# A change to a kernel

A Trainium2 kernel in Tile for eight cores. Each change is traced through the code before it is run; then its result is given, and at the end why.

## The inputs

From the reference program:

~~~python
kernel_name = 'mk_flamingo_gated_d1_seqx_r4_b375f2'
~~~

The reference program's inputs, by name, type and shape, before any split over the cores:

~~~text
x: bfloat16 [4, 512, 512]
ctx_1024: bfloat16 [4, 512, 256]
g_xattn: bfloat16 [1]
g_ffn: bfloat16 [1]
L0_xattn_in_proj_w: bfloat16 [512, 256]
L0_xattn_conv_w: bfloat16 [512, 4]
L0_xattn_conv_b: bfloat16 [512]
L0_xattn_x_proj_w: bfloat16 [48, 512]
L0_xattn_dt_proj_w: bfloat16 [512, 16]
L0_xattn_dt_proj_b: bfloat16 [512]
L0_xattn_A_log: bfloat16 [512, 16]
L0_xattn_D: bfloat16 [512]
L0_ffn_W1: bfloat16 [7, 512, 512]
L0_ffn_Wg: bfloat16 [7, 512, 512]
L0_ffn_W2: bfloat16 [7, 512, 512]
L0_ffn_Ws1: bfloat16 [512, 512]
L0_ffn_Wsg: bfloat16 [512, 512]
L0_ffn_Ws2: bfloat16 [512, 512]
L0_ffn_gate_w: bfloat16 [512, 7]
L0_ffn_gate_b: bfloat16 [7]
L0_ffn_biases: bfloat16 [7]
~~~

## The kernel

This version passes the check below. Parts that the changes do not touch are left out, as marked.

~~~python
import concourse.bass as bass
from concourse import mybir
from concourse.masks import make_identity
from concourse.kernels.custom_comms.mesh import tile_mesh_alltoall_device, tile_mesh_allgather_device
BF = mybir.dt.bfloat16
F32 = mybir.dt.float32
U32 = mybir.dt.uint32
I32 = mybir.dt.int32
ACT = mybir.ActivationFunctionType
ALU = mybir.AluOpType
AX = mybir.AxisListType
GROUPS = [list(range(8))]
B, L, DX, DM, NS, DR = 4, 512, 512, 256, 16, 16
NE = 7
CHUNKS = [(0, 256), (256, 256)]
# ... lines 16 to 19 left out
        "L0_xattn_dt_proj_w": ("core_a", None),
        "L0_xattn_dt_proj_b": ("core_a",),
        "L0_xattn_A_log": ("core_a", None),
        "L0_xattn_D": ("core_a",),
    }
def kernel(tc, ins, outs):
    nc = tc.nc
    out = outs[0]
    V, S, G, T = nc.vector, nc.scalar, nc.gpsimd, nc.tensor
    from contextlib import ExitStack
    with ExitStack() as es:
        const = es.enter_context(tc.sbuf_pool(name="const", bufs=1))
        work = es.enter_context(tc.sbuf_pool(name="work", bufs=2))
        dram = es.enter_context(tc.tile_pool(name="dram", bufs=1, space=bass.MemoryType.DRAM))
        psm = es.enter_context(tc.psum_pool(name="psm", bufs=1))
        ssm_sb = tc.sbuf_pool(name="ssm_sb", bufs=1)
        sp = ssm_sb.__enter__()
        S.preload_act_table_set("exp_and_others")
        order = tc.manual_schedule()
        order.__enter__()
        ctx_sb = sp.tile([128, 4, DM], BF, name="ctx_sb")
        w_sb = sp.tile([128, 2, 2, DM], BF, name="w_sb")
        nc.sync.dma_start(out=w_sb[:], in_=ins["L0_xattn_in_proj_w"][:, :].rearrange("(h p t) d -> p h t d", h=2, t=2))
        S.dma_start(out=ctx_sb[:], in_=ins["ctx_1024"][0].rearrange("(t p) d -> p t d", p=128))
        cw_bf = sp.tile([128, 2, 2, 4], BF, name="cw_bf")
        nc.sync.dma_start(out=cw_bf[:], in_=ins["L0_xattn_conv_w"][:, :].rearrange("(h p t) k -> p h t k", h=2, t=2))
        xp_sb = sp.tile([48, 512], BF, name="xp_sb")
        S.dma_start(out=xp_sb[:], in_=ins["L0_xattn_x_proj_w"][:, :])
        cb_row = sp.tile([128, 512], BF, name="cb_row")
        G.memset(cb_row[:], 0.0)
        nc.sync.dma_start(out=cb_row[0:1, :], in_=ins["L0_xattn_conv_b"][:].unsqueeze(0))
        dtw_sb = sp.tile([128, 2, DR], BF, name="dtw_sb")
        S.dma_start(out=dtw_sb[:], in_=ins["L0_xattn_dt_proj_w"][:, :].rearrange("(p t) r -> p t r", t=2))
        dtwT = sp.tile([DR + 1, 128, 2], BF, name="dtwT")
        nc.sync.dma_start(out=dtwT[DR:DR + 1, :, :].rearrange("o p t -> o (p t)"), in_=ins["L0_xattn_dt_proj_b"][:].unsqueeze(0))
        alog = sp.tile([128, 2, NS], BF, name="alog")
        S.dma_start(out=alog[:], in_=ins["L0_xattn_A_log"][:, :].rearrange("(p t) r -> p t r", t=2))
        bias_bc = const.tile([128, 8], BF, name="bias_bc")
        V.memset(bias_bc[:], -1e30)
        ident = const.tile([128, 128], BF, name="ident")
        make_identity(nc, ident[:])
        pidx_i = const.tile([128, 1], I32, name="pidx_i")
# ... lines 62 to 64 left out
        G.dma_start(out=bias_bc[:, 0:NE], in_=ins["L0_ffn_biases"][:].unsqueeze(0).broadcast_to([128, NE]))
        g_bf = const.tile([128, 2], BF, name="g_bf")
        G.dma_start(out=g_bf[:, 0:1], in_=ins["g_xattn"][:].unsqueeze(0).broadcast_to([128, 1]))
        G.dma_start(out=g_bf[:, 1:2], in_=ins["g_ffn"][:].unsqueeze(0).broadcast_to([128, 1]))
        D_bf = sp.tile([128, 2], BF, name="D_bf")
        G.dma_start(out=D_bf[:], in_=ins["L0_xattn_D"][:].rearrange("(p t) -> p t", t=2))
        gb_col = const.tile([NE, 1], BF, name="gb_col")
        G.dma_start(out=gb_col[:], in_=ins["L0_ffn_gate_b"][:].unsqueeze(1))
        gw_sb = sp.tile([128, 4, NE], BF, name="gw_sb")
        G.dma_start(out=gw_sb[:], in_=ins["L0_ffn_gate_w"][:, :].rearrange("(k p) e -> p k e", p=128))
        xflat = ins["x"][:, :, :].rearrange("b l d -> (b l) d")
        z_sb = sp.tile([128, 2, 512], BF, name="z_sb")
        nc.sync.dma_start(out=z_sb[:], in_=xflat[bass.ds((pid % 4) * 512 + (pid // 4) * 256, 256), :].rearrange("(p t) d -> p t d", t=2))
        xt_sb = []
        for c, (l0, Lc) in enumerate(CHUNKS):
# ... lines 80 to 84 left out
        w1s, wgs, w2s = [None] * 8, [None] * 8, [None] * 8
# ... lines 86 to 93 left out
        def load_all_weights():
# ... lines 95 to 97 left out
        ssm_ps = tc.psum_pool(name="ssm_ps", bufs=1)
        sps = ssm_ps.__enter__()
        def misc(shape, name, dt=F32, bufs=2):
            return psm.tile(shape, dt, name=name, tag="misc", bufs=bufs)
        mhalf = const.tile([128, 1], F32, name="mhalf")
        V.memset(mhalf[:], -0.5)
        halves = sp.tile([128, 256], BF, name="halves")
        G.memset(halves[:], 0.5)
        xpad = sp.tile([128, 4, 3 + 512], BF, name="xpad")
        V.memset(xpad[:, :, 0:3], 0.0)
        pidx = const.tile([128, 1], F32, name="pidx")
        V.tensor_copy(pidx[:], pidx_i[:])
        I4 = sp.tile([128, 128, 4], BF, name="I4")
        V.tensor_copy(I4[:], ident[:].unsqueeze(2).broadcast_to([128, 128, 4]))
        I16 = sp.tile([128, 128, NS], BF, name="I16")
        G.tensor_copy(I16[:], ident[:].unsqueeze(2).broadcast_to([128, 128, NS]))
        dtlo = []
        for c, (l0, Lc) in enumerate(CHUNKS):
# ... lines 116 to 121 stand in the diff
        for i in range(20):
            T.matmul(wps[:], warm[:], warm[:], start=True, stop=True)
        V.tensor_scalar(cw_bf[:], cw_bf[:], 0.5, None, op0=ALU.mult)
        diagcw = sp.tile([128, 4, 128, 4], BF, name="diagcw", tag="diag", bufs=1)
        def mk_diag(e):
            V.tensor_tensor(diagcw[:, e], I4[:], cw_bf[:, e // 2, e % 2, :].unsqueeze(1).broadcast_to([128, 128, 4]), op=ALU.mult)
        mk_diag(0)
        WT = sp.tile([128, 2, 4, 128], BF, name="WT")
        ctxT = sp.tile([128, 2, 512], BF, name="ctxT")
        for dk in range(2):
            pt = sps.tile([128, 4, 128], BF, name="ptw", tag="dbu", bufs=2)
            for e in range(4):
                T.transpose(pt[:, e, :], w_sb[:, e // 2, e % 2, dk * 128:(dk + 1) * 128], ident[:])
            (S.copy if dk else V.tensor_copy)(WT[:, dk], pt[:])
        for hl_ in range(2):
            pt = misc([128, 2, 2, 128], "pt", BF)
            for q in range(2):
                lt = hl_ * 2 + q
                for dk in range(2):
                    T.transpose(pt[:, dk, q, :], ctx_sb[:, lt, dk * 128:(dk + 1) * 128], ident[:])
# ... lines 142 to 150 stand in the diff
            xips[c, ep] = xp2
        def in_proj_ev(c, ep, cp):
            l0, Lc = CHUNKS[c]
            cp(xpad[:, ep * 2:ep * 2 + 2, 3 + l0:3 + l0 + Lc], xips[c, ep][:])
        zst, zrs = [], []
        def z_stats(t):
            st = work.tile([128, 6], F32, name="st")
# ... lines 158 to 171 stand in the diff
            xc = misc([128, 2, Lc], "xc")
            for q in range(2):
                e = ep * 2 + q
                for k in range(4):
                    T.matmul(xc[:, q, :], diagcw[:, e, :, k], xpad[:, e, l0 + k:l0 + k + Lc], start=(k == 0), stop=False)
                T.matmul(xc[:, q, :], cb_row[:, bass.ds((e // 2) * 256 + e % 2, 128, step=2)], halves[:, 0:Lc], start=False, stop=True)
            xcs[c, ep] = xc
        def conv_th(c, ep):
            xc = xcs[c, ep]
            th = work.tile([128, 2, CHUNKS[c][1]], BF, name="th")
            S.activation(th[:], xc[:], ACT.Tanh)
            xcs[c, ep] = xc, th
        def conv_u(c, ep):
            xc, th = xcs[c, ep]
            V.scalar_tensor_tensor(u[c][:, ep * 2:ep * 2 + 2, :], th[:], 1.0, xc[:], op0=ALU.add, op1=ALU.mult)
        for ep in range(2):
            in_proj_mm(0, ep)
            in_proj_ev(0, ep, S.copy if ep else V.tensor_copy)
        xpT = sp.tile([128, 4, 48], BF, name="xpT")
        xq = sps.tile([128, 4, 48], BF, name="xq", tag="y", bufs=1)
        for e in range(4):
            T.transpose(xq[:, e, :], xp_sb[:, bass.ds((e // 2) * 256 + e % 2, 128, step=2)], ident[0:48, 0:48])
        mk_diag(1)
        conv_mm(0, 0)
        An = sp.tile([128, 2, NS], F32, name="An")
        S.activation(An[:], alog[:], ACT.Exp)
        tg = const.tile([128, 2], F32, name="tg")
        S.activation(tg[:], g_bf[:], ACT.Tanh)
        conv_th(0, 0)
        mk_diag(2)
        mk_diag(3)
        conv_mm(0, 1)
        conv_th(0, 1)
        S.preload_act_table_set("natural_log_exp_and_others")
        V.tensor_copy(xpT[:], xq[:])
# ... lines 207 to 222 stand in the diff
        def xproj_mm(c):
            l0, Lc = CHUNKS[c]
            xd = misc([48, Lc], "xd")
            for e in range(4):
                T.matmul(xd[:], xpT[:, e, :], u[c][:, e, :], start=(e == 0), stop=(e == 3))
            nq = Lc // 128
            bt = misc([128, nq, NS], "bt")
            for q in range(nq):
                for e in range(4):
# ... lines 232 to 238 stand in the diff
            cb_t = sp.tile([128, NS // 2, Lc], BF, name=f"cbc{c}_{i}", tag=f"cbc{(2 * c + i) % 3}", bufs=1)
            nc.sync.dma_start(out=cb_t[:], in_=crows[c][i * 8:(i + 1) * 8, :].unsqueeze(0).broadcast_to([128, NS // 2, Lc]))
            cbc[c].append(cb_t)
        def xproj_bc(c):
            l0, Lc = CHUNKS[c]
            nq = Lc // 128
            bt_sb = sp.tile([128, nq, NS], BF, name=f"BT{c}")
            S.copy(bt_sb[:], bts[c][:])
            BT.append(bt_sb)
            crow = sp.tile([48, Lc], BF, name=f"crow{c}")
            S.copy(crow[32:48, :], xds[c][32:48, :])
            crow_d = dram.tile([NS, Lc], BF, name=f"crow_d{c}")
            nc.sync.dma_start(out=crow_d[:], in_=crow[32:48, :])
            crows.append(crow_d)
            cbc.append([])
            for i in range(2 if c == 0 else 1):
                load_c(c, i)
        def own_u(c):
            o = sp.tile([128, 2, CHUNKS[c][1]], BF, name=f"uo{c}")
            V.tensor_copy(o[:], u[c][:, bass.ds(half_v * 2, 2), :])
            uo.append(o)
        delta, du, duT, dps, xms = [], [], [], [], []
        def dt_mm(c):
            l0, Lc = CHUNKS[c]
            dp = misc([128, 2, Lc], "dp")
            dps.append(dp)
            for t in range(2):
                T.matmul(dp[:, t, :], dtwT[:, :, t], dtlo[c][:], start=True, stop=True)
        def dt_clamp(c):
            l0, Lc = CHUNKS[c]
# ... lines 269 to 285 stand in the diff
        def duT_mm(c, t):
            nq = CHUNKS[c][1] // 128
            tp = misc([128, nq, 128], "tp", BF)
            for q in range(nq):
                T.transpose(tp[:, q, :], du[c][:, t, q * 128:(q + 1) * 128], ident[:])
            tps_[c, t] = tp
        def duT_ev(c, t, cp):
            cp(duT[c][:, :, t, :], tps_[c, t][:])
        def mk_a0(c):
            for t in range(2):
                a = sp.tile([128, NS], BF, name=f"a0_{c}_{t}")
                S.activation(a[:], An[:, t, :], ACT.Exp, scale=delta[c][:, t, 0:1])
                a0[c, t] = a
        db = []
        def alloc_db(c):
            db.append([sp.tile([128, 128, NS], BF, name=f"db{c}_{q}", **(dict(tag="diag", bufs=1) if (c, q) == (1, 0) else {})) for q in range(CHUNKS[c][1] // 128)])
        alloc_db(0)
        def mk_db(c, q, n0, n1, eng):
            eng.tensor_tensor(db[c][q][:, :, n0:n1], I16[:, :, n0:n1], BT[c][:, q, n0:n1].unsqueeze(1).broadcast_to([128, 128, n1 - n0]), op=ALU.mult)
        xproj_mm(0)
        V.tensor_scalar(An[:], An[:], -1.0, None, op0=ALU.mult)
        tgh = const.tile([128, 2], F32, name="tgh")
        V.tensor_scalar(tgh[:], tg[:], 0.5, None, op0=ALU.mult)
        xproj_dtlo(0)
        dt_mm(0)
# ... lines 311 to 321 stand in the diff
        duT_mm(0, 0)
# ... lines 323 to 335 stand in the diff
            S.activation(zt[:], zns[t][:], ACT.Tanh, scale=0.5)
# ... lines 337 to 361 stand in the diff
            for kt in range(4):
                T.transpose(gq[:, kt, :], gw_sb[:, kt, :], ident[:])
            gT = sp.tile([NE, 4, 128], BF, name="gT")
            S.copy(gT[:], gq[:])
            gp = misc([128, 4, NE], "gp")
            for kt in range(4):
                T.matmul(gp[:, kt, :], gT[:, kt, :], sel8[0:NE, 0:NE], start=True, stop=True)
            S.copy(gwp[:], gp[:])
        a0h = {}
        GN = 4
        NG = NS // GN
        groups = [(c, t, g) for c in range(len(CHUNKS)) for t in range(2) for g in range(NG)]
        dAs, pbs, hs, hcs, ys, sends, recvs = {}, {}, {}, {}, {}, {}, {}
# ... lines 375 to 382 stand in the diff
        def mk_dBu(i):
            c, t, g = groups[i]
            Lc = CHUNKS[c][1]
            nq, per_bank = Lc // 128, 512 // Lc
            pb = sps.tile([128, GN, Lc], F32, name="pb", tag="dbu", bufs=2)
            for j in range(GN // per_bank):
                n0 = g * GN + j * per_bank
                js = slice(j * per_bank, (j + 1) * per_bank)
                for q in range(nq):
                    T.matmul(pb[:, js, q * 128:(q + 1) * 128], duT[c][:, q, t, :], db[c][q][:, :, n0:n0 + per_bank].rearrange("p l n -> p n l"),
                             start=(q == 0), stop=(q == nq - 1 and not c), skip_group_check=True)
                if c:
                    T.matmul(pb[:, js, 0:1], ident[:], a0h[c, t][:, n0:n0 + per_bank].unsqueeze(2), start=False, stop=True, skip_group_check=True)
            pbs[i] = pb
        def scan(i):
            c, t, g = groups[i]
            h = sp.tile([128, GN, CHUNKS[c][1]], BF, name="h", bufs=6)
            V.tensor_tensor_scan(h[:].rearrange("p a b -> p (a b)"), dAs[i][:].rearrange("p a b -> p (a b)"),
                                 pbs[i][:].rearrange("p a b -> p (a b)"), 0.0, op0=ALU.mult, op1=ALU.add)
            hs[i] = h
        def mk_hc(i):
# ... lines 404 to 410 stand in the diff
            gs = slice(g * GN, (g + 1) * GN)
            if (c + 1, t) not in a0h:
                a0h[c + 1, t] = const.tile([128, NS], BF, name=f"a0h{c}_{t}")
            G.tensor_tensor(a0h[c + 1, t][:, gs], a0[c + 1, t][:, gs], hs[i][:, :, CHUNKS[c][1] - 1], op=ALU.mult)
        def mk_y(i):
            c, t, g = groups[i]
            Lc = CHUNKS[c][1]
            if g == 0:
                ys[c, t] = sps.tile([128, Lc], F32, name="y", tag="y", bufs=1)
                T.matmul(ys[c, t][:], diagD[:, t, :], uo[c][:, t, :], start=True, stop=False)
            for j in range(GN):
                T.matmul(ys[c, t][:], ident[:], hcs[i][:, j, :], start=False, stop=(g == NG - 1 and j == GN - 1))
        def mk_send(c, t):
            l0, Lc = CHUNKS[c]
            if t == 0:
                sends[c] = const.tile([128, 8, 2, Lc // 8], BF, name=f"send{c}")
            V.scalar_tensor_tensor(sends[c][:, :, t, :], ys[c, t][:].rearrange("p (s l) -> p s l", s=8), tgh[:, 0:1],
# ... lines 428 to 432 left out
        x1s, xnT, wbc, outp = {}, {}, {}, {}
        def route_steps(c):
            l0, Lc = CHUNKS[c]
            n = Lc // 8
            tk = 4 * n
            st_ = {}
            def r0():
                recv = recvs[c]
                rv = work.tile([128, 2, 2, 4, n], BF, name="rv")
                for h in range(2):
                    V.tensor_copy(rv[:, h], recv[:, h * 4:(h + 1) * 4].rearrange("p b t l -> p t b l"))
                xp_ = misc([tk, 512], "x1p")
                T.matmul(xp_[:], ident[0:tk, 0:tk], xt_sb[c][:], start=True, stop=False, skip_group_check=True)
                for kt in range(4):
                    T.matmul(xp_[:, bass.ds((kt // 2) * 256 + kt % 2, 128, step=2)], rv[:, kt // 2, kt % 2].rearrange("p b l -> p (b l)"), ident[:], start=False, stop=(kt == 3), skip_group_check=True)
                st_["xp"] = xp_
            def r1():
                st = work.tile([tk, 6], F32, name="st2")
                V.bn_stats(st[:], st_["xp"][:])
                x1 = const.tile([tk, 512], F32, name=f"x1{c}")
                S.copy(x1[:], st_["xp"][:])
                x1s[c] = x1
                st_["st"] = st
            def r2():
                mv = work.tile([tk, 2], F32, name="mv2")
                V.bn_aggr(mv[:], st_["st"][:])
                ve = work.tile([tk, 1], F32, name="ve")
                V.tensor_scalar(ve[:], mv[:, 1:2], 1e-5, None, op0=ALU.add)
# ... lines 461 to 469 stand in the diff
                st_["xnp"] = xnp
# ... lines 471 to 476 stand in the diff
                T.matmul(lg[:], gb_col[:].broadcast_to([NE, tk]), sel8[0:NE, 0:NE], start=False, stop=True)
                xnT[c] = xn
                st_["lg"] = lg
            def r5():
                lg = st_["lg"]
                mx = work.tile([tk, 1], F32, name="mx")
                V.tensor_reduce(mx[:], lg[:], axis=AX.X, op=ALU.max, negate=True)
                pe = work.tile([tk, 8], F32, name="pe")
                G.memset(pe[:], 0.0)
                ps_ = work.tile([tk, 1], F32, name="psx")
                S.activation(pe[:, 0:NE], lg[:], ACT.Exp, bias=mx[:], accum_out=ps_[:])
                st_["pe"], st_["ps"] = pe, ps_
            def r6():
                pe = st_["pe"]
                rp = work.tile([tk, 1], F32, name="rp")
                V.reciprocal(rp[:], st_["ps"][:])
                bi = work.tile([tk, 8], F32, name="bi")
                V.scalar_tensor_tensor(bi[:], pe[:], rp[:], bsort[0:tk, :], op0=ALU.mult, op1=ALU.add)
                b8 = work.tile([tk, 8], F32, name="b8")
                V.max(b8[:], bi[:])
                wm = work.tile([tk, 8], F32, name="wm")
                ws = work.tile([tk, 1], F32, name="ws")
                V.scalar_tensor_tensor(wm[:], bi[:], b8[:, 2:3], pe[:], op0=ALU.is_ge, op1=ALU.mult, accum_out=ws[:])
# ... lines 500 to 513 stand in the diff
                else:
                    outp[c] = sps.tile([tk, 512], F32, name=f"outp{c}", tag="y", bufs=1)
            return [r0, r1, r2, r3, r4, r5, r6]
# ... lines 517 to 533 stand in the diff
            S.activation(th[:], hpss[c, s][:, 0], ACT.Tanh, scale=0.5)
            ths[c, s] = th
        def ex_dve(c, s):
            tk = CHUNKS[c][1] // 2
            sl = const.tile([128, 4, tk], BF, name="esl", tag="esl", bufs=2)
            V.scalar_tensor_tensor(sl[:], ths[c, s][:], 1.0, hpss[c, s][:, 0], op0=ALU.add, op1=ALU.mult)
            hid = const.tile([128, 4, tk], BF, name="hid", tag="hid", bufs=2)
            V.tensor_tensor(hid[:], sl[:], hpss[c, s][:, 1], op=ALU.mult)
            hids[c, s] = hid
        def ex_w2(c, s, first):
            for ht in range(4):
                T.matmul(outp[c][:], hids[c, s][:, ht, :], w2s[s][:, ht, :], start=(first and ht == 0), stop=False, skip_group_check=True)
        def finish(c, tail):
# ... lines 547 to 589 stand in the diff
            if 0 <= i + LB < n_g and i + LB >= 0:
# ... lines 591 to 599 stand in the diff
                c, t, g = groups[k]
                if g == NG - 1:
# ... lines 602 to 623 stand in the diff
        def optional(c, s):
            if s >= NE:
                return
            with tc.If(nact > s):
                ex_xw(c, s, V)
                ex_mm(c, s)
                ex_act(c, s)
                ex_dve(c, s)
                ex_w2(c, s, False)
                optional(c, s + 1)
        with tc.sbuf_pool(name="tail_sb", bufs=1) as tail:
            nact_s = nc.sync.value_load(nact_i[0:1, 0:1], min_val=3, max_val=7)
            for s in range(NR, NE):
                load_routed(s, tail, cond=nact_s > s, bounds_check="skip_entire_dma")
# ... lines 638 to 653 stand in the diff
        ssm_ps.__exit__(None, None, None)
~~~

## The check

Each version is built for the chip and then run in the instruction-level simulator with its race detector on. The run must end, and the outputs must be finite and agree with the reference within bounds. A version can fail by a data race, a semaphore race, a deadlock, NaN or inf, wrong values, a read of memory that it has not written, or a refusal by the build. The simulator fills memory that was never written with NaN and refuses most reads of bytes that still belong to an earlier tile. Tile gives a tile its slot at its first write; tiles of one tag take their slots in the order in which the code first writes them, while other ready work may be reordered; a deadlock over slots is found when the kernel is built. The race detector takes semaphore waits and drains, with what follows from them, as order. Queue order serves between TensorE's matmuls and transposes, except in the row-tile case below; on another engine it does not order a compute instruction's write after an earlier compute instruction's read, whatever the distance. It also counts as data races, when nothing orders them, two engines on one PSUM bank and 32-partition quadrant, reads included; two matmuls from different row tiles of one tiling mode into one bank and quadrant; and two Pool instructions in which different Q7 cores both read or both write the same 16 partitions, the cores being counted from each operand's start partition. A wait on an engine's compute instruction covers its earlier compute instructions. Most reads of SBUF or PSUM bytes last written under another tensor's name are refused, padding included.

## Change 1, to the kernel above

~~~diff
--- before.py
+++ after.py
@@ -116,6 +116,16 @@
             dl = sp.tile([DR + 1, Lc], BF, name=f"dtlo{c}")
             G.memset(dl[:], 1.0)
             dtlo.append(dl)
+        dA_bufs = []
+        for i in range(5):
+            d = sp.tile([128, 4, 256], F32, name=f"dA{i}")
+            G.memset(d[:, :, 0:1], 0.0)
+            dA_bufs.append(d)
+        diagD = sp.tile([128, 2, 128], BF, name="diagD")
+        Dv = sp.tile([128, 2], F32, name="Dv")
+        G.tensor_copy(Dv[:], D_bf[:])
+        for t in range(2):
+            G.tensor_scalar(diagD[:, t, :], ident[:], Dv[:, t:t + 1], None, op0=ALU.mult)
         warm = sp.tile([128, 128], BF, name="warm")
         V.memset(warm[:], 0.0)
         wps = misc([128, 128], "wps")
@@ -142,9 +152,9 @@
             (S.copy if hl_ else V.tensor_copy)(ctxT[:, :, hl_ * 256:hl_ * 256 + 256], pt[:].rearrange("p a b c -> p a (b c)"))
         u = [sp.tile([128, 4, Lc], BF, name=f"u{c}") for c, (l0, Lc) in enumerate(CHUNKS)]
         xips = {}
-        def in_proj_mm(c, ep):
-            l0, Lc = CHUNKS[c]
-            xp2 = sps.tile([128, 2, Lc], F32, name="xip", tag="dbu", bufs=2)
+        def in_proj_mm(c, ep, **kw):
+            l0, Lc = CHUNKS[c]
+            xp2 = sps.tile([128, 2, Lc], F32, name="xip", **(kw or dict(tag="dbu", bufs=2)))
             for q in range(2):
                 for dk in range(2):
                     T.matmul(xp2[:, q, :], WT[:, dk, ep * 2 + q, :], ctxT[:, dk, l0:l0 + Lc], start=(dk == 0), stop=(dk == 1))
@@ -158,14 +168,25 @@
             V.bn_stats(st[:], z_sb[:, t, :])
             zst.append(st)
         def z_rstd():
+            mvs, ves = [], []
             for t in range(2):
-                mv = work.tile([128, 2], F32, name="mv")
-                V.bn_aggr(mv[:], zst[t][:])
-                ve = work.tile([128, 1], F32, name="zve")
-                V.tensor_scalar(ve[:], mv[:, 1:2], 1e-5, None, op0=ALU.add)
+                mvs.append(work.tile([128, 2], F32, name="mv"))
+                ves.append(work.tile([128, 1], F32, name="zve"))
+            for t in range(2):
+                V.bn_aggr(mvs[t][:], zst[t][:])
+            V.max(bsort[:], bias_bc[:])
+            for t in range(2):
+                V.tensor_scalar(ves[t][:], mvs[t][:, 1:2], 1e-5, None, op0=ALU.add)
+            for t in range(2):
                 rs = work.tile([128, 1], F32, name="rs")
-                G.tensor_tensor(rs[:], ve[:], mhalf[:], op=ALU.pow)
-                zrs.append((mv, rs))
+                G.tensor_tensor(rs[:], ves[t][:], mhalf[:], op=ALU.pow)
+                zrs.append((mvs[t], rs))
+            V.max_index(bidx[:], bsort[:], bias_bc[:])
+            V.tensor_scalar(thr[:], bsort[:, 2:3], -1.001, None, op0=ALU.add)
+            V.tensor_copy(bidx_f[:], bidx[:])
+            V.tensor_scalar(cand[:], bsort[:], thr[:], 0.0, op0=ALU.is_ge, op1=ALU.add, accum_out=nact_f[:])
+            V.tensor_scalar(sel8[:], bidx_f[0:8, :], pidx[0:8, :], None, op0=ALU.is_equal)
+            V.tensor_copy(nact_i[:], nact_f[:])
         xcs = {}
         def conv_mm(c, ep):
             l0, Lc = CHUNKS[c]
@@ -207,16 +228,22 @@
         dq = sps.tile([DR, 2, 128], BF, name="dq", tag="y", bufs=1)
         for t in range(2):
             T.transpose(dq[:, t, :], dtw_sb[:, t, :], ident[:])
-        for ep in range(2):
-            in_proj_mm(1, ep)
+        in_proj_mm(1, 0)
+        in_proj_ev(1, 0, S.copy)
         z_stats(0)
         conv_u(0, 0)
+        V.tensor_copy(dtwT[0:DR, :, :].rearrange("r p t -> r t p"), dq[:])
+        in_proj_mm(1, 1, tag="y", bufs=1)
         z_stats(1)
-        V.tensor_copy(dtwT[0:DR, :, :].rearrange("r p t -> r t p"), dq[:])
         conv_u(0, 1)
-        z_rstd()
         bsort = const.tile([128, 8], BF, name="bsort")
         bidx = const.tile([128, 8], U32, name="bidx")
+        thr = const.tile([128, 1], F32, name="thr")
+        cand = const.tile([128, 8], F32, name="cand")
+        nact_f = const.tile([128, 1], F32, name="nact_f")
+        nact_i = const.tile([128, 1], I32, name="nact_i")
+        bidx_f = const.tile([128, 8], F32, name="bidx_f")
+        sel8 = const.tile([8, 8], BF, name="sel8")
         uo, cbc, BT = [], [], []
         a0 = {}
         xds, bts = {}, {}
@@ -232,7 +259,7 @@
                     T.matmul(bt[:, q, :], u[c][:, e, q * 128:(q + 1) * 128], xpT[:, e, 16:32], start=(e == 0), stop=(e == 3))
             xds[c], bts[c] = xd, bt
         def xproj_dtlo(c):
-            V.tensor_copy(dtlo[c][0:DR, :], xds[c][0:DR, :])
+            (S.copy if c else V.tensor_copy)(dtlo[c][0:DR, :], xds[c][0:DR, :])
         crows = []
         def load_c(c, i):
             Lc = CHUNKS[c][1]
@@ -269,17 +296,15 @@
             xm = sp.tile([128, 2, Lc], F32, name=f"delta{c}")
             xms.append(xm)
             delta.append(xm)
-            for t in range(2):
-                V.tensor_scalar(xm[:, t, :], dps[c][:, t, :], 30.0, None, op0=ALU.min)
             du.append(sp.tile([128, 2, Lc], BF, name=f"du{c}"))
             duT.append(sp.tile([128, Lc // 128, 2, 128], BF, name=f"duT{c}"))
         def soft_act(c):
             for t in range(2):
-                S.activation(xms[c][:, t, :], xms[c][:, t, :], ACT.Exp)
-            for t in range(2):
+                S.activation(xms[c][:, t, :], dps[c][:, t, :], ACT.Abs)
+                S.activation(xms[c][:, t, :], xms[c][:, t, :], ACT.Exp, scale=-1.0)
                 S.activation(xms[c][:, t, :], xms[c][:, t, :], ACT.Ln, bias=1.0)
         def soft_max(c, t):
-            V.tensor_tensor(delta[c][:, t, :], dps[c][:, t, :], xms[c][:, t, :], op=ALU.max)
+            V.scalar_tensor_tensor(delta[c][:, t, :], dps[c][:, t, :], 0.0, xms[c][:, t, :], op0=ALU.max, op1=ALU.add)
         def mk_du(c, t, eng):
             eng.tensor_tensor(du[c][:, t, :], delta[c][:, t, :], uo[c][:, t, :], op=ALU.mult)
         tps_ = {}
@@ -311,11 +336,10 @@
         xproj_bc(0)
         own_u(0)
         dt_clamp(0)
-        in_proj_ev(1, 0, S.copy)
+        z_rstd()
         for g in range(4):
             mk_db(0, 1, 4 * g, 4 * g + 4, G)
         mk_db(0, 0, 0, 4, V)
-        in_proj_ev(1, 1, V.tensor_copy)
         soft_act(0)
         soft_max(0, 0)
         mk_du(0, 0, V)
@@ -323,13 +347,14 @@
         soft_max(0, 1)
         duT_ev(0, 0, V.tensor_copy)
         mk_du(0, 1, V)
-        duT_mm(0, 1)
         sz = sp.tile([128, 2, 512], BF, name="sz")
         zns, zts = [], []
         def sz_norm(t):
             mv, rs = zrs[t]
+            nb = work.tile([128, 1], F32, name="nb")
+            V.scalar_tensor_tensor(nb[:], mv[:, 0:1], -1.0, rs[:], op0=ALU.mult, op1=ALU.mult)
             zn = work.tile([128, 512], BF, name="zn")
-            V.tensor_scalar(zn[:], z_sb[:, t, :], mv[:, 0:1], rs[:], op0=ALU.subtract, op1=ALU.mult)
+            S.activation(zn[:], z_sb[:, t, :], ACT.Identity, scale=rs[:], bias=nb[:])
             zns.append(zn)
         def sz_th(t):
             zt = work.tile([128, 512], BF, name="zt")
@@ -337,25 +362,6 @@
             zts.append(zt)
         def sz_mul(t):
             V.scalar_tensor_tensor(sz[:, t, :], zts[t][:], 1.0, zns[t][:], op0=ALU.add, op1=ALU.mult)
-        diagD = sp.tile([128, 2, 128], BF, name="diagD")
-        def make_route_consts():
-            Dv = const.tile([128, 2], F32, name="Dv")
-            G.tensor_copy(Dv[:], D_bf[:])
-            for t in range(2):
-                G.tensor_scalar(diagD[:, t, :], ident[:], Dv[:, t:t + 1], None, op0=ALU.mult)
-        make_route_consts()
-        thr = const.tile([128, 1], F32, name="thr")
-        cand = const.tile([128, 8], F32, name="cand")
-        nact_f = const.tile([128, 1], F32, name="nact_f")
-        nact_i = const.tile([128, 1], I32, name="nact_i")
-        bidx_f = const.tile([128, 8], F32, name="bidx_f")
-        sel8 = const.tile([8, 8], BF, name="sel8")
-        def make_order():
-            V.tensor_scalar(thr[:], bsort[:, 2:3], -1.001, None, op0=ALU.add)
-            V.tensor_scalar(cand[:], bsort[:], thr[:], 0.0, op0=ALU.is_ge, op1=ALU.add, accum_out=nact_f[:])
-            V.tensor_copy(nact_i[:], nact_f[:])
-            V.tensor_copy(bidx_f[:], bidx[:])
-            V.tensor_scalar(sel8[:], bidx_f[0:8, :], pidx[0:8, :], None, op0=ALU.is_equal)
         gwp = const.tile([128, 4, NE], BF, name="gwp")
         def make_gate():
             gq = misc([NE, 4, 128], "gq", BF)
@@ -375,8 +381,7 @@
         def mk_dA(i):
             c, t, g = groups[i]
             Lc = CHUNKS[c][1]
-            dA = sp.tile([128, GN, Lc], F32, name="dA", bufs=5)
-            G.memset(dA[:, :, 0:1], 0.0)
+            dA = dA_bufs[i % 5]
             for j in range(GN):
                 S.activation(dA[:, j, 1:Lc], delta[c][:, t, 1:Lc], ACT.Exp, scale=An[:, t, g * GN + j:g * GN + j + 1])
             dAs[i] = dA
@@ -404,7 +409,7 @@
             c, t, g = groups[i]
             gs = slice(g * GN, (g + 1) * GN)
             hc = sp.tile([128, GN, CHUNKS[c][1]], BF, name="hc", bufs=3)
-            G.tensor_tensor(hc[:], hs[i][:], cbc[c][g * GN // 8][:, (g * GN) % 8:(g * GN) % 8 + GN, :], op=ALU.mult)
+            (V if i == len(groups) - 1 else G).tensor_tensor(hc[:], hs[i][:], cbc[c][g * GN // 8][:, (g * GN) % 8:(g * GN) % 8 + GN, :], op=ALU.mult)
             hcs[i] = hc
         def carry(i):
             c, t, g = groups[i]
@@ -461,9 +466,14 @@
                 r = work.tile([tk, 1], F32, name="r")
                 G.tensor_tensor(r[:], ve[:], mhalf[0:tk, 0:1], op=ALU.pow)
                 st_["mv"], st_["r"] = mv, r
-            def r3():
-                xr = work.tile([tk, 512], BF, name="xr")
-                V.tensor_scalar(xr[:], x1s[c][:], st_["mv"][:, 0:1], st_["r"][:], op0=ALU.subtract, op1=ALU.mult)
+            def r3(part=None):
+                if part is not True:
+                    xr = work.tile([tk, 512], BF, name="xr")
+                    V.tensor_scalar(xr[:], x1s[c][:], st_["mv"][:, 0:1], st_["r"][:], op0=ALU.subtract, op1=ALU.mult)
+                    st_["xr"] = xr
+                    if part is False:
+                        return
+                xr = st_["xr"]
                 xnp = misc([128, 4, tk], "xnp", BF)
                 for kt in range(4):
                     T.transpose(xnp[:, kt, :], xr[:, kt * 128:(kt + 1) * 128], ident[0:tk, 0:tk])
@@ -471,6 +481,9 @@
             def r4():
                 xn = const.tile([128, 4, tk], BF, name=f"xnT{c}")
                 S.copy(xn[:], st_["xnp"][:])
+                xw = const.tile([128, 4, tk], BF, name="xw", tag="xw", bufs=3)
+                S.activation(xw[:], st_["xnp"][:], ACT.Copy, scale=tgh[:, 1:2])
+                xws[c, 7] = xw
                 lg = misc([tk, NE], "lg")
                 for kt in range(4):
                     T.matmul(lg[:], xn[:, kt, :], gwp[:, kt, :], start=(kt == 0), stop=False)
@@ -500,14 +513,13 @@
                 V.reciprocal(ws[:], ws[:])
                 wf = work.tile([tk, 8], BF, name="wf")
                 V.tensor_scalar(wf[:], wm[:], ws[:], tgh[0:tk, 1:2], op0=ALU.mult, op1=ALU.mult)
-                V.tensor_copy(wf[:, 7:8], tgh[0:tk, 1:2])
                 wb = const.tile([128, 8, tk], BF, name=f"wbc{c}")
-                for q in (1, 0):
+                for q in (0, 1):
                     wbp = misc([128, 4, tk], "wbp")
-                    for j in range(4):
+                    for j in range(4 - q):
                         s = q * 4 + j
                         T.matmul(wbp[:, j, :], wf[:, s:s + 1].broadcast_to([tk, 128]), ident[0:tk, 0:tk], start=True, stop=True)
-                    S.copy(wb[:, q * 4:(q + 1) * 4, :], wbp[:])
+                    S.copy(wb[:, q * 4:q * 4 + 4 - q, :], wbp[:, 0:4 - q, :])
                 wbc[c] = wb
                 if c == 0:
                     outp[c] = psm.tile([tk, 512], F32, name=f"outp{c}", tag=f"outp{c}", bufs=1)
@@ -517,17 +529,19 @@
         xws, hpss, ths, hids = {}, {}, {}, {}
         def ex_xw(c, s, eng):
             tk = CHUNKS[c][1] // 2
-            xw = const.tile([128, 4, tk], BF, name="xw", tag="xw", bufs=2)
+            xw = const.tile([128, 4, tk], BF, name="xw", tag="xw", bufs=3)
             eng.tensor_tensor(xw[:], xnT[c][:], wbc[c][:, s, :].unsqueeze(1).broadcast_to([128, 4, tk]), op=ALU.mult)
             xws[c, s] = xw
-        def ex_mm(c, s):
+        def ex_mm(c, s, i=None):
             tk = CHUNKS[c][1] // 2
-            hps = sps.tile([128, 2, 4, tk], F32, name="hps", tag="dbu", bufs=2)
-            for i, (w, xx) in enumerate(((w1s, xnT[c]), (wgs, xws[c, s]))):
+            if not i:
+                hpss[c, s] = sps.tile([128, 2, 4, tk], F32, name="hps", tag="dbu", bufs=2)
+            hps = hpss[c, s]
+            for i_ in ((0, 1) if i is None else (i,)):
+                w, xx = ((w1s, xnT[c]), (wgs, xws.get((c, s))))[i_]
                 for ht in range(4):
                     for kt in range(4):
-                        T.matmul(hps[:, i, ht, :], w[s][:, kt, ht * 128:(ht + 1) * 128], xx[:, kt, :], start=(kt == 0), stop=(kt == 3))
-            hpss[c, s] = hps
+                        T.matmul(hps[:, i_, ht, :], w[s][:, kt, ht * 128:(ht + 1) * 128], xx[:, kt, :], start=(kt == 0), stop=(kt == 3))
         def ex_act(c, s):
             tk = CHUNKS[c][1] // 2
             th = const.tile([128, 4, tk], BF, name="eth", tag="eth", bufs=2)
@@ -547,43 +561,44 @@
             l0, Lc = CHUNKS[c]
             n = Lc // 8
             tk = 4 * n
-            ob = tail.tile([tk, 512], BF, name=f"ob{c}")
-            V.tensor_tensor(ob[:], outp[c][:], x1s[c][:], op=ALU.add)
-            ev = tail.tile([tk, 8, 512], BF, name=f"every{c}")
-            tile_mesh_allgather_device(tc, ev[:], ob[:], "R p f -> S p R f", replica_groups=GROUPS)
-            for b in range(4):
-                eng = nc.sync if b % 2 else nc.scalar
-                eng.dma_start(out=out[b, l0:l0 + Lc, :].rearrange("(r j) d -> j r d", r=8), in_=ev[b * n:(b + 1) * n])
-        def sort_bias():
-            V.max_with_indices(bsort[:], bidx[:], bias_bc[:])
-            make_order()
+            for q in range(2):
+                qs = slice(q * 256, (q + 1) * 256)
+                ob = tail.tile([tk, 256], BF, name=f"ob{c}_{q}")
+                V.tensor_tensor(ob[:], outp[c][:, qs], x1s[c][:, qs], op=ALU.add)
+                ev = tail.tile([tk, 8, 256], BF, name=f"every{c}_{q}")
+                tile_mesh_allgather_device(tc, ev[:], ob[:], "R p f -> S p R f", replica_groups=GROUPS)
+                for b in range(4):
+                    eng = nc.sync if b % 2 else nc.scalar
+                    eng.dma_start(out=out[b, l0:l0 + Lc, qs].rearrange("(r j) d -> j r d", r=8), in_=ev[b * n:(b + 1) * n])
         R0, R1 = route_steps(0), route_steps(1)
         L0 = [7] + list(range(NR))
         extra = {
-            -1: [lambda: duT_ev(0, 1, S.copy), lambda: mk_db(0, 0, 4, 8, V)],
-            0: [lambda: mk_db(0, 0, 8, 16, V), lambda: conv_mm(1, 0), lambda: S.preload_act_table_set("exp_and_others"), lambda: conv_th(1, 0),
-                lambda: sz_norm(0), sort_bias, load_all_weights],
-            1: [lambda: conv_u(1, 0), lambda: sz_norm(1), lambda: conv_mm(1, 1), lambda: conv_th(1, 1), lambda: sz_th(0), lambda: sz_th(1),
+            -1: [lambda: duT_mm(0, 1), lambda: mk_db(0, 0, 4, 8, V), lambda: duT_ev(0, 1, S.copy)],
+            0: [lambda: mk_db(0, 0, 8, 16, V), lambda: in_proj_ev(1, 1, S.copy), lambda: conv_mm(1, 0), lambda: S.preload_act_table_set("exp_and_others"),
+                lambda: conv_th(1, 0), lambda: sz_norm(0), lambda: sz_norm(1), load_all_weights],
+            1: [lambda: conv_u(1, 0), lambda: conv_mm(1, 1), lambda: conv_th(1, 1), lambda: sz_th(0), lambda: sz_th(1),
                 lambda: S.preload_act_table_set("natural_log_exp_and_others")],
             2: [lambda: conv_u(1, 1), lambda: xproj_mm(1), lambda: sz_mul(0)],
-            3: [lambda: xproj_dtlo(1), lambda: dt_mm(1), lambda: xproj_bc(1), lambda: own_u(1), lambda: sz_mul(1)],
-            4: [lambda: dt_clamp(1), lambda: soft_act(1)],
-            5: [lambda: soft_max(1, 0), lambda: mk_du(1, 0, V), lambda: duT_mm(1, 0), lambda: soft_max(1, 1), lambda: mk_du(1, 1, V), lambda: duT_mm(1, 1),
-                lambda: duT_ev(1, 0, S.copy), lambda: duT_ev(1, 1, S.copy), lambda: mk_a0(1), lambda: S.preload_act_table_set("exp_and_others"),
-                lambda: [carry(j) for j in range(6)]],
-            6: [lambda: load_c(1, 1), lambda: alloc_db(1), lambda: mk_db(1, 0, 0, 8, V), lambda: mk_db(1, 1, 0, 8, V)],
+            3: [lambda: xproj_dtlo(1), lambda: xproj_bc(1), lambda: dt_mm(1), lambda: own_u(1), lambda: sz_mul(1)],
+            4: [lambda: dt_clamp(1), lambda: soft_act(1), lambda: alloc_db(1), lambda: mk_db(1, 1, 0, 8, V)],
+            5: [lambda: soft_max(1, 0), lambda: mk_du(1, 0, G), lambda: soft_max(1, 1), lambda: mk_du(1, 1, G), lambda: mk_a0(1),
+                lambda: S.preload_act_table_set("exp_and_others"), lambda: [carry(j) for j in range(6)]],
+            6: [lambda: duT_mm(1, 0), lambda: duT_mm(1, 1), lambda: duT_ev(1, 0, S.copy), lambda: duT_ev(1, 1, S.copy), lambda: load_c(1, 1),
+                lambda: mk_db(1, 0, 0, 8, V)],
             7: [lambda: mk_db(1, 0, 8, 16, V), lambda: mk_db(1, 1, 8, 16, V)],
             8: [make_gate],
-            11: [R0[0]],
-            12: [R0[1], R0[2]],
-            13: [R0[3], R0[4]],
-            14: [R0[5]],
-            15: [R0[6], lambda: ex_xw(0, 7, V), lambda: ex_mm(0, 7)],
+            10: [R0[0]],
+            11: [R0[1], R0[2]],
+            12: [R0[3], R0[4]],
+            13: [R0[5]],
+            14: [R0[6]],
+            15: [lambda: ex_xw(0, 0, V), lambda: ex_mm(0, 7, 0)],
+            16: [lambda: ex_act(0, 7)],
         }
         LA, LB, LY = 3, 1, 2
         n_g = len(groups)
         nA = 0
-        for i in range(-LA, n_g + LY + 1):
+        for i in range(-LA, n_g + LY):
             while nA < n_g and nA <= i + LA and groups[nA][0] < len(delta) and (groups[nA][0] == 0 or i >= 6):
                 mk_dA(nA)
                 nA += 1
@@ -591,9 +606,6 @@
                 mk_dBu(i + LB)
             if 0 <= i < n_g:
                 scan(i)
-                mk_hc(i)
-                if groups[i][0] + 1 < len(CHUNKS) and (groups[i][0] + 1, groups[i][1]) in a0:
-                    carry(i)
             k = i - LY
             if 0 <= k < n_g:
                 mk_y(k)
@@ -602,22 +614,49 @@
                     mk_send(c, t)
                     if t == 1:
                         a2a(c)
+            if 0 <= i < n_g:
+                mk_hc(i)
+                if groups[i][0] + 1 < len(CHUNKS) and (groups[i][0] + 1, groups[i][1]) in a0:
+                    carry(i)
             for f in extra.get(i, ()):
                 f()
-        moe = [(0, s) for s in L0]
-        ins_ = {1: [R1[0]], 2: [R1[1], R1[2]], 3: [R1[3], R1[4]], 4: [R1[5], R1[6]]}
-        for j, (c, s) in enumerate(moe):
-            if j:
-                ex_mm(c, s)
-            if j + 1 < len(moe):
-                ex_xw(c, moe[j + 1][1], V if j == 0 else G)
-            ex_act(c, s)
-            ex_dve(c, s)
-            if j:
-                ex_w2(c, moe[j - 1][1], j == 1)
-            for f in ins_.get(j, ()):
-                f()
-        ex_w2(0, L0[-1], False)
+        r0, r1, r2, r3, r4, r5, r6 = R1
+        ex_mm(0, 7, 1)
+        ex_xw(0, 1, G)
+        ex_mm(0, 0, 0)
+        ex_mm(0, 0, 1)
+        ex_act(0, 0)
+        ex_dve(0, 7)
+        ex_xw(0, 2, G)
+        ex_w2(0, 7, True)
+        ex_dve(0, 0)
+        r0()
+        ex_mm(0, 1, 0)
+        ex_mm(0, 1, 1)
+        ex_act(0, 1)
+        ex_w2(0, 0, False)
+        r1()
+        r2()
+        ex_dve(0, 1)
+        ex_xw(0, 3, G)
+        ex_mm(0, 2, 0)
+        ex_mm(0, 2, 1)
+        ex_act(0, 2)
+        r3(False)
+        ex_w2(0, 1, False)
+        r3(True)
+        r4()
+        ex_dve(0, 2)
+        ex_mm(0, 3, 0)
+        ex_mm(0, 3, 1)
+        r5()
+        ex_act(0, 3)
+        ex_w2(0, 2, False)
+        r6()
+        ex_mm(1, 7, 0)
+        ex_dve(0, 3)
+        ex_act(1, 7)
+        ex_w2(0, 3, False)
         order.__exit__(None, None, None)
         nact = nc.values_load(nact_i[0:1, 0:1], min_val=3, max_val=7)
         ssm_sb.__exit__(None, None, None)
@@ -638,16 +677,16 @@
             optional(0, NR)
             finish(0, tail)
             with tc.manual_schedule():
-                moe = [(1, s) for s in L0]
-                ex_xw(1, moe[0][1], V)
-                for j, (c, s) in enumerate(moe):
-                    ex_mm(c, s)
-                    if j + 1 < len(moe):
-                        ex_xw(c, moe[j + 1][1], V if j == 0 else G)
-                    ex_act(c, s)
-                    ex_dve(c, s)
+                ex_xw(1, 0, V)
+                ex_mm(1, 7, 1)
+                for j, s in enumerate(L0):
                     if j:
-                        ex_w2(c, moe[j - 1][1], j == 1)
+                        ex_mm(1, s)
+                        ex_act(1, s)
+                        ex_w2(1, L0[j - 1], j == 1)
+                    ex_dve(1, s)
+                    if j + 2 < len(L0):
+                        ex_xw(1, L0[j + 2], G)
                 ex_w2(1, L0[-1], False)
             optional(1, NR)
             finish(1, tail)
~~~

### Trace

**1. Hunks in order.**
- dA becomes five fixed tiles `dA0..4` [128,4,256] F32, with column 0 set once by Pool. `diagD` and `Dv` move up, `Dv` into `sp`.
- `in_proj_mm` takes a tag. (1,1) goes to PSUM tag `y`, and (1,0) is evacuated early on ACT.
- `z_rstd` is split by stage and absorbs the bias sort. It is called after `dt_clamp(0)`.
- Softplus becomes max(x,0)+ln(1+exp(-|x|)), read straight from PSUM tile `dp`.
- `duT_mm(0,1)` moves to extra[-1]. `sz_norm` moves to ACT.
- `mk_hc` moves after `mk_y`, and the last one runs on V.
- `r3` gets two parts, `r4` writes `xw` for expert 7, and `r6` drops weight column 7.
- `xw` has 3 slots, and `ex_mm` can be halved.
- `finish` splits into two 256-column gathers.
- The c=0 expert loop is unrolled, with part of (1,7) issued before the conditional blocks.

**2. dA buffers.** There are 2·2·4 = 16 groups, each with Lc=256. `mk_dA(i)` writes columns 1..255 of `dA_bufs[i % 5]`; column 0 is the Pool memset, made before any scan, under the same tile.
At i=0 buffers 0..3 are filled and scan(0) reads buffer 0. At i=6 `mk_dA(8)` and `mk_dA(9)` write buffers 3 and 4, last read by scans 3 and 4. At i=12 `mk_dA(15)` writes buffer 0, last read by scan 10. Tile tracks these write-after-read pairs because each buffer is one tile. Nothing overwrites column 0.

**3. Names moved up.** `Dv` reads `D_bf`, whose DMA is issued above; `ident` is built above. `bsort`, `thr`, `cand`, `nact_f`, `nact_i`, `bidx_f` and `sel8` are allocated before the call of `z_rstd`, though after its `def`, which is legal Python. In order, `max` writes `bsort`, `max_index` writes `bidx`, then `thr`, `bidx_f`, `cand`, `sel8` and `nact_i` follow. `pidx` was copied earlier. `sel8` is first used in `make_gate` at i=8. Every input has a writer.

**4. Tag `y`, one slot.** The sequence is `xq`, `dq`, `xip(1,1)`, `ys`... `dq` is read by `V.tensor_copy(dtwT[0:DR...` before `in_proj_mm(1,1,...)`. That copy sits behind `conv_u(0,0)` on V, which needs PE and ACT work already issued, so PE waits without a cycle. `xip(1,1)` (2 KiB, one bank) is read by `in_proj_ev(1,1, S.copy)` at extra[0]; `ys[0,0]` is first written at i=2. `conv_mm(1,0)` at extra[0] needs `xpad` blocks 0..1 from `in_proj_ev(1,0)`, and `conv_mm(1,1)` at extra[1] needs the later one. Both precede.

**5. Softplus.** For t=0 ACT runs Abs, Exp, Ln, then starts Abs for t=1 on the same `dp` bank. Can V's `soft_max(c,0)` read that bank at the same time? Read against read is a collision per the Trainium skill's PSUM page. Tile serializes any same-bank pair of two engines within a tensor, so this pair is ordered. The V instruction takes one PSUM input and one SBUF input, in place at the same addresses. The skill's ScalarE page puts abs in every table set as filler. At extra[4] the natural_log_exp set is active from extra[1]. The formula equals softplus.

**6. Tag `misc`, two slots.** For c=0: `xd`, `bt`, `dp`, `tp00`, then `tp01` at extra[-1]; by then `soft_max(0,1)` has freed `dp` and `duT_ev(0,0)` has freed `tp00`. `mk_dBu(0)` at i=-1 precedes extra[-1] but needs only t=0 and db columns 0..3, both ready. `mk_dBu(4)`, the first with t=1, is at i=3.
For c=1: `xd`, `bt` at 2; `xproj_bc(1)` now precedes `dt_mm(1)`, so slots are free; two `tp` at 6 after `soft_max(1,1)` at 5. `mk_dBu(8)` at i=7 finds `duT`, `db` columns 0..7 and `a0h[1,0]` (carries 0..3 at extra[5]). `db[1][0]` in tag `diag` is written at 6, after `diagcw`'s last read in `conv_mm(1,1)` at 1.

**7. h and hc.** `h` has six slots: h0..h5 survive until the carries at extra[5]; scan(6) waits for `carry(0)` on Pool, which waits on earlier V work (`soft_max`, ahead of `mk_du`) and on ACT's `mk_a0(1)`, issued before it. `hc` has three slots, and `mk_y(i-2)` now precedes `mk_hc(i)`. `cbc0` is reloaded at 6 after `mk_hc(5)`.

**8. Router and shared expert.** `r4` writes `xws[c,7]` as Copy with a per-partition scale `tgh[:,1:2]`; ScalarE takes scale as a [128,1] operand. Old weight column 7 was `tgh` too, so values agree to bf16 rounding. `wbp` for q=1 writes three columns and the copy reads `0:4 - q` = three; `ex_xw(c,7)` is nowhere called, so `wb[:,7]` stays unread. `r3(False)` stores `xr`; `r3(True)` fetches it. `a2a(0)` is at i=9 (k=7), and R0[0] at 10 follows it.

**9. Expert slots, c=0.** `dbu`: pb14's slot goes to hps(0,7) at i=15, pb15's to (0,0). (0,1) follows `ex_dve(0,7)`, (0,2) follows `ex_dve(0,0)`, (0,3) follows `ex_dve(0,1)`, and (1,7) follows `ex_dve(0,2)`. `xw`: (0,7), (0,0), (0,1), then (0,2) after `ex_mm(0,7,1)`, (0,3) after `ex_mm(0,0,1)`, and (1,7) after `ex_mm(0,1,1)`. `eth` and `hid` never hold more than two. `hps[:,0]` and `hps[:,1]` are 2 KiB each, separate banks, so Tanh beside the second matmul half does not collide. The loop ends at i=17, so extra[16] runs.

**10. Tiles held across the conditional blocks.** hps(1,7), eth(1,7) and xw(1,7) live until after `finish(0, tail)`. Do experts in `optional(0, NR)` starve? `dbu` and `eth` have one slot left, and each expert finishes `ex_dve` before recursing. `xw` has two left. With strict rotation a later expert would meet the held slot, but Tile allocates from the free pool, so the freed slot serves.
NR's value is left out; old `ins_` with key 4 requires at least five entries in `L0`, agreeing with experts 7,0..3 here.

**11. c=1 loop and finish.** `ex_mm(1,7,1)` uses the held tile; `ex_xw(1, L0[j + 2], G)` covers entries 2 on, and entry 1 is `ex_xw(1, 0, V)`. `ex_w2(1,7,True)` at j=1 clears the bank, and later calls add. `outp[1]` in tag `y` follows `mk_send(1,1)`. In `finish`, both DMA sides are [32,8,256]; names differ per half, and total bytes are unchanged. The gather helper's inner resources are not printed, and nothing printed limits the calls.

**12. Weighing.** No certain fault was found. The riskiest change is holding (1,7) across the conditional experts, closed by allocation from the free pool; the next is the shared `dp` bank, closed by Tile's same-bank ordering. The forecast is that the version passes.

Verdict before the run: it passes the check (chance of passing: 80 in 100).

### Result

The version deadlocked.

~~~text
concourse.bass_interp.DeadlockException: Deadlock detected!
Tile hps_1382 (needed by I-1379, BassTileConditionalBlock from kernel.py::666) is waiting for a slot of tag 'dbu' of pool 'ssm_ps' (bufs=2); only 1 of that tag's slots is held (by hps_1279), but this control-flow block can't start until as many are free as its body uses.
If the tiles on a line above must be live at the same time, raise bufs= for their tag or give some of them another tag.
Core 0, ins I-1518, InstTensorTensor from kernel.py::567 deadlocked waiting for instruction I-1516, InstMatmult from kernel.py::559 to complete in instruction I-1518
Core 0, ins I-1518, InstTensorTensor from kernel.py::567 deadlocked waiting for instruction I-1424, InstMatmult from kernel.py::559 to complete in instruction I-1518
Core 0, ins I-1524, InstRemoteDMABroadcastHostgenTriggerAnt from custom_comms/mesh.py::144 deadlocked waiting for instruction I-1518, InstTensorTensor from kernel.py::567 to complete in instruction I-1524
Core 0, ins I-1525, InstRemoteWaitInc from custom_comms/mesh.py::156 deadlocked waiting for instruction I-1524, InstRemoteDMABroadcastHostgenTriggerAnt from custom_comms/mesh.py::144 to complete in instruction I-1525
Core 0, ins I-1526, InstDMACopy from kernel.py::572 deadlocked waiting for instruction I-1525, InstRemoteWaitInc from custom_comms/mesh.py::156 to complete in instruction I-1526
Core 0, ins I-1527, InstDMACopy from kernel.py::572 deadlocked waiting for instruction I-1525, InstRemoteWaitInc from custom_comms/mesh.py::156 to complete in instruction I-1527
Core 0, ins I-1531, InstTensorTensor from concourse/kern
~~~

## Trying a fix

The message, cut at its end, says that the block containing `hps_1382` needs more free `dbu` slots of `ssm_ps` than the one left: `hps_1279` holds the other. `ex_mm(1, 7, 0)`, added before `optional(0, NR)`, takes that slot. Its readers `ex_mm(1, 7, 1)` and `ex_dve(1, 7)` come after `finish(0, tail)`. The recursion puts all optional experts into the outer block, likely three (4 to 6), so its body claims both slots before it starts. Step 10 wrongly judged one enough. PSUM is full: `dbu` four banks, `misc` two, `y` and `outp0` one each. So `hps(1,7)` must start after the block. The same slip holds `eth` through `ex_act(1, 7)`, and `xw` through `r4`, one of three slots. Expert 7 therefore needs its own `xw` tag.

~~~diff
--- before.py
+++ after.py
@@ -482,5 +482,5 @@
                 xn = const.tile([128, 4, tk], BF, name=f"xnT{c}")
                 S.copy(xn[:], st_["xnp"][:])
-                xw = const.tile([128, 4, tk], BF, name="xw", tag="xw", bufs=3)
+                xw = const.tile([128, 4, tk], BF, name="xw7", tag="xw7", bufs=1)
                 S.activation(xw[:], st_["xnp"][:], ACT.Copy, scale=tgh[:, 1:2])
                 xws[c, 7] = xw
@@ -530,5 +530,5 @@
         def ex_xw(c, s, eng):
             tk = CHUNKS[c][1] // 2
-            xw = const.tile([128, 4, tk], BF, name="xw", tag="xw", bufs=3)
+            xw = const.tile([128, 4, tk], BF, name="xw", tag="xw", bufs=2)
             eng.tensor_tensor(xw[:], xnT[c][:], wbc[c][:, s, :].unsqueeze(1).broadcast_to([128, 4, tk]), op=ALU.mult)
             xws[c, s] = xw
@@ -654,7 +654,5 @@
         ex_w2(0, 2, False)
         r6()
-        ex_mm(1, 7, 0)
         ex_dve(0, 3)
-        ex_act(1, 7)
         ex_w2(0, 3, False)
         order.__exit__(None, None, None)
@@ -679,5 +677,6 @@
             with tc.manual_schedule():
                 ex_xw(1, 0, V)
-                ex_mm(1, 7, 1)
+                ex_mm(1, 7)
+                ex_act(1, 7)
                 for j, s in enumerate(L0):
                     if j:
~~~

No slot of `dbu`, `eth` or `xw` is then held when `optional(0, NR)` starts. The `xw` bytes stay three tiles: two shared and one for expert 7. Two shared slots suffice, since (0,2) follows `ex_mm(0,0,1)`, (0,3) follows `ex_mm(0,1,1)`, and the c=1 loop does likewise. Tile (1,7) reuses the `xw7` slot after `ex_mm(0,7,1)`. The remaining risk is a fault in the split gathers or races that the deadlock hid. Chance of passing: 82 in 100.

The patched version passed the check.

The run confirms that freeing the slots cures the fault for the check; no chip ran it. It gives up the first-half matmuls and Tanh of (1,7) ahead of the block. `ex_mm(1, 7, 1)` is no reader: it writes. "must start after the block" is too strong: `misc` has slots that `optional`'s printed body leaves alone. The `eth` and `xw` moves are untested alone; experts 4 to 6 rest on `NR`, left out.

## Why change 1 failed

The rule comes from the message: the block "can't start until as many are free as its body uses". The kernel before the change ran the same block with two `dbu` slots, so the body's use counts as no more than 2; with one held it failed, so it counts as more than 1. What protected these lines was that no `hps` tile of c=1 was written before `finish(0, tail)`.

On a chip. The build stops while the instructions are being ordered, so no program exists and nothing reaches a chip.

The trace in hindsight. Step 10 went wrong. It found the right tile, "`dbu` and `eth` have one slot left, and each expert finishes `ex_dve` before recursing", then assumed that slots recycle inside the conditional and closed with "Tile allocates from the free pool". That leaves out what the block needs free before it can start. Tile schedules everything inside an `If` as a discrete unit, so the question was whether the whole body's slots are free at entry.

The printed code showed the risk. `optional(c, s + 1)` is nested inside the same `with tc.If(nact > s):`, so its `hps` tiles belong to the outer body. The patched version leaves the `hps` tiles of that body alone and writes the `hps` tile of (1,7) after it.

Step 12 repeated the closure. The recounted dA, `misc`, `h` and `dbu` figures before the block stand.

To carry over. When a change moves a tile's first write ahead of a Tile `If` and leaves its last use behind it, compare the slots free at entry with the slots of that tag that the body uses, nested arms included. That number never exceeds `bufs`, however many tiles of the tag the body writes. Here the body needed both slots free at entry, so do not rely on reuse from one arm to the next to make a single free slot enough.
